# A change to a kernel

A Trainium2 kernel in raw Bass. Each change is traced through the code before it is run; then its result is given, and at the end why.

## The inputs

From the reference program:

~~~python
kernel_name = 'mk_conv_preact_d4_conv_nchw16_r4_77368a'
~~~

The reference program's inputs, by name, type and shape:

~~~text
x: float32 [8, 16, 128, 128]
L0_conv_w_experts: float32 [3, 16, 16, 3, 3]
L0_conv_bias: float32 [16]
L0_conv_fc_w: float32 [3, 16]
L0_conv_fc_b: float32 [3]
L1_conv_weight: float32 [16, 1, 3, 3]
L3_conv_w1: float32 [64, 128]
L3_conv_w2: float32 [64, 64]
L3_conv_w3: float32 [64, 64]
L3_conv_w4: float32 [64, 64]
L3_conv_w5: float32 [64, 64]
~~~

## The kernel

This version passes the check below. Parts that the changes do not touch are left out, as marked.

~~~python
from contextlib import ExitStack
import numpy as np
import concourse.bass as bass
from concourse import mybir
F32 = mybir.dt.float32
F32R = mybir.dt.float32r
ALU = mybir.AluOpType
ACT = mybir.ActivationFunctionType
AX = mybir.AxisListType
B, C, H, W = 8, 16, 128, 128
R = 8
K = H // R
P = R * C
N = K * W
Q = 4
KB = K // Q
CH = KB * W
EXPERTS = 3
HID = 64
M = P // 32
BOX = 17
RAD = BOX // 2
PITCH = W + BOX
EPS = 1e-5
WIN = 2 * R * C // 4
ORDER = (0, 2, 1, 3)
LAYERS = 4
CONSTS = {}
# ... lines 29 to 48 left out
        at, cols = 0, []
# ... lines 50 to 57 left out
def build(nc, x, w_experts, conv_bias, fc_w, fc_b, w_depth, w1, w2, w3, w4, w5, con_early, con_channel, con_late, out):
    with ExitStack() as ctx:
        def sb(name, shape, dtype=F32):
            return ctx.enter_context(nc.sbuf_tensor(name, shape, dtype))
        def pb(name, shape):
            return ctx.enter_context(nc.psum_tensor(name, shape, F32))
        def sem(name):
            return ctx.enter_context(nc.semaphore(name))
        def const(name, rows=None):
            table, at, n = CONSTS[name]
            return tables[table][0:rows or tables[table].shape[0], at:at + n]
# ... lines 69 to 71 left out
        y2 = sb("y2", [P, K * PITCH + BOX])
# ... lines 73 to 85 left out
        NAT = 4 * P
        CHANNEL = con_channel.shape[1]
        LATE = con_late.shape[1]
# ... lines 89 to 112 left out
        st = [stat[:, k, 7:9] for k in range(4)]
# ... lines 114 to 122 left out
        psm = pb("psm", [P, 512])
# ... lines 124 to 128 left out
        zeroed = sem("zeroed")
# ... lines 130 to 132 left out
        stat_step = [sem(f"stat_step{k}") for k in range(4)]
        sums_mm = [sem(f"sums_mm{k}") for k in range(4)]
        norm_step = [sem(f"norm_step{k}") for k in range(4)]
        y0_written = sem("y0_written")
        y1_written = sem("y1_written")
        y2_written = sem("y2_written")
        y3_written = sem("y3_written")
        y3_edges = sem("y3_edges")
        y2_scaled = sem("y2_scaled")
        box_rows = sem("box_rows")
# ... lines 143 to 149 left out
        conv_mm = [sem(f"conv_mm{k}") for k in range(3)]
# ... lines 151 to 166 left out
        ov = out.rearrange("b c (k r) w -> b r c k w", r=R)
        def sample(i, j=None):
            if j is None:
                return xs[:, bass.ds(i * N, N)]
            return xs[:, bass.ds(i * N + j * CH, CH)]
        def blocks(t, j):
            return t[:, j * KB:(j + 1) * KB, :]
        def own_rows(t, c):
            return t[:, 1 + c * KB:1 + (c + 1) * KB, :]
        STAT = Q + 5
        NORM = 2
        ROUTE = 6
        MIX = 5
        SPREAD = 5
        WIN0 = 14 * 16
        WIN1 = 12 * 16
        LOAD = 16
        STACK = 10 * 16
        Y0 = 8
        def zn(j, q, l, m):
            return j * (Q * LAYERS * M) + (q * LAYERS + l) * M + m + 1
        def clips(j, q):
            return (1, 3) if isinstance(j, int) and (j == B - 1 or j == B - 2 and q == 0) else ()
        def carried(j, q):
            return isinstance(j, int) and j == B - 1 and q < Q - 1
# ... lines 192 to 195 left out
        def clip_n(j, q, l, m):
            return steps(j, q, l, m, clips)
# ... lines 198 to 201 left out
        def elus(l):
            return g_last if l == LAYERS - 1 else g
        def has(i):
            return not isinstance(i, int) or 0 <= i < B
        def part_before(t, p):
            if p:
                return t - 1, p - 1
            return None if isinstance(t, int) and t == 1 else (t - 2, Q - 1)
        def rounds(eng, one):
            one(1)
            with eng.Fori(2, B - 3) as t:
                one(t)
            for t in range(B - 3, B + 1):
                one(t)
        def spread(eng, i):
            eng.wait_ge(mix_step, i * MIX + MIX)
            if not (isinstance(i, int) and i == 0):
                eng.wait_ge(conv_mm[0], 2 * i)
            mixed = wmix[:, 0, :].rearrange("p (o a b) -> p a b o", a=3, b=3)
            mask = const("tap_mask").rearrange("p (a r) -> p a r", a=3)
            for kh in range(3):
                part = tpart[:, kh - 1, :, :] if kh else t0[:, :, :]
                eng.tensor_tensor(
                    part.rearrange("p b (r o) -> p b r o", o=C),
                    mixed[:, kh, :, :].unsqueeze(2).to_broadcast([P, 3, 2, C]),
                    mask[:, kh, :].unsqueeze(1).unsqueeze(3).to_broadcast([P, 3, 2, C]), ALU.mult).then_inc(spread_step, 1)
            eng.wait_ge(spread_step, i * SPREAD + 2)
            eng.tensor_tensor(t0[:, :, :], t0[:, :, :], tpart[:, 0, :, :], ALU.add).then_inc(spread_step, 1)
            eng.wait_ge(spread_step, i * SPREAD + 4)
            eng.tensor_tensor(t0[:, :, :], t0[:, :, :], tpart[:, 1, :, :], ALU.add).then_inc(spread_step, 1)
# ... lines 232 to 242 left out
        def windows0(eng, i, halves, last):
            for h in halves:
                eng.wait_ge(y0_written, Y0 * i + Y0 // 2 * (h + 1))
                for dst, rows in around(y0, win0, h, False):
                    eng.dma_start(dst, rows).then_inc(win0_in, 16)
                dst, rows = ((win0[1][3 * C:4 * C, K - 1:K], y0[6 * C:7 * C, K - 1:K]) if h else
                             (win0[0][0:C, 0:1], y0[C:2 * C, 0:1]))
                eng.dma_start(dst, rows).then_inc(win0_in, 16)
            if last:
                for h in range(2):
                    for dst, rows in around(y0, win0, h, True):
                        eng.dma_start(dst, rows).then_inc(win0_in, 16)
        def windows1(eng, i, halves, last):
            for h in halves:
                eng.wait_ge(y1_written, 2 * i + h + 1)
                for dst, rows in around(y1, win1, h, False):
                    eng.dma_start(dst, rows).then_inc(win1_in, 16)
            if last:
                for h in range(2):
                    for dst, rows in around(y1, win1, h, True):
                        eng.dma_start(dst, rows).then_inc(win1_in, 16)
        def stacks(eng, i, h):
            eng.wait_ge(near_rows, Q * i + 2 * h + 2)
            if not (isinstance(i, int) and i == 0):
                eng.nop(nofuse=True)
                eng.wait_ge(z_mm, zn(i - 1, 2 * h + 1, 0, M - 1))
                eng.nop(nofuse=True)
            lo, hi = h * K // 2, (h + 1) * K // 2
            up, down = max(lo, 1), max(lo - 1, 0)
            for m in range(M):
                a, b = max(2 * m - 1, 0), min(2 * m + 3, R)
                at = C * (a - 2 * m + 1)
                eng.dma_start(stack[m][at:at + C * (b - a), lo:hi], near_sum[C * a:C * b, lo:hi]).then_inc(stack_in[h], 16)
                eng.dma_start(stack[m][4 * C:6 * C, lo:hi], y3[2 * C * m:2 * C * m + 2 * C, lo:hi, 1:W + 1]).then_inc(stack_in[h], 16)
            eng.dma_start(stack[0][0:C, up:hi], near_sum[7 * C:P, up - 1:hi - 1]).then_inc(stack_in[h], 16)
            eng.dma_start(stack[3][3 * C:4 * C, down:hi - 1], near_sum[0:C, down + 1:hi]).then_inc(stack_in[h], 16)
        block = ctx.enter_context(nc.Block())
        @block.sync
        def _(sp):
            def load(i):
                sp.dma_start(xs[:, bass.ds(i * N, N)].rearrange("p (k w) -> p k w", w=W), xv[i]).then_inc(x_loaded, 16)
            load(0)
            sp.dma_start(tables[0], con_early).then_inc(s_early, 16)
            def store(j):
                sp.wait_ge(out_evac, Q * j + Q)
                sp.dma_start(ov[j] if isinstance(j, int) else ov[bass.ds(j, 1)].rearrange("b r c k w -> (b r) c k w"),
                             xs[:, bass.ds(j * N, N)].rearrange("p (k w) -> p k w", w=W)).then_inc(out_stored, 16)
            def one(t):
                if has(t - 2):
                    store(t - 2)
                if has(t + 1):
                    sp.wait_ge(conv_mm[1], 2 * (t + 1))
                    sp.nop(nofuse=True)
                    windows1(sp, t + 1, range(2), True)
                if has(t + 2):
                    sp.wait_ge(conv_mm[0], 2 * (t + 2))
                    sp.nop(nofuse=True)
                    windows0(sp, t + 2, range(2), True)
                if has(t):
                    stacks(sp, t, 0)
                    stacks(sp, t, 1)
            sp.dma_start(tables[2], con_late).then_inc(s_late, 16)
            sp.wait_ge(x_loaded, LOAD)
            load(1)
            sp.wait_ge(zeroed, N_ZEROED)
            windows0(sp, 0, (0,), False)
            sp.wait_ge(x_loaded, LOAD * 2)
            load(2)
            windows1(sp, 0, (0,), False)
            sp.wait_ge(conv_mm[0], 2)
            windows0(sp, 1, range(2), True)
            sp.wait_ge(x_loaded, LOAD * 3)
            load(3)
            sp.wait_ge(conv_mm[1], 2)
            windows1(sp, 1, range(2), True)
            sp.wait_ge(conv_mm[0], 4)
            windows0(sp, 2, range(2), True)
            stacks(sp, 0, 0)
            stacks(sp, 0, 1)
            for i in range(4, B):
                sp.wait_ge(x_loaded, LOAD * i)
                load(i)
            rounds(sp, one)
            store(B - 1)
            sp.wait_ge(out_stored, B * LOAD)
        @block.gpsimd
        def _(pool):
            pool.memset(wnat[:, :, :], 0.0).then_inc(zeroed, 1)
            pool.memset(w5T[:, :, :], 0.0).then_inc(zeroed, 1)
            pool.memset(win1[0][:, 0, :], 0.0).then_inc(zeroed, 1)
            pool.memset(win1[1][:, K - 1, :], 0.0).then_inc(zeroed, 1)
            for at in (0, W + 1):
                pool.memset(y1[:, :, at:at + 1], 0.0).then_inc(zeroed, 1)
            pool.memset(y2[:, :], 0.0).then_inc(zeroed, 1)
            pool.memset(box_sum[:, 0, :], 0.0).then_inc(zeroed, 1)
            pool.memset(box_sum[:, K + 1, :], 0.0).then_inc(zeroed, 1)
            pool.memset(stack[0][:, 0, :], 0.0).then_inc(zeroed, 1)
            pool.memset(stack[3][:, K - 1, :], 0.0).then_inc(zeroed, 1)
            pool.wait_ge(zeroed, N_ZEROED)
            pool.wait_ge(s_early, 16)
            def scales(i, k):
                pool.wait_ge(stat_step[k], i * STAT + STAT)
                pool.tensor_tensor(st[k][:, 0:1], nv[k][:, 1:2], const("neg_half"), ALU.pow).then_inc(norm_step[k], 1)
                pool.wait_ge(norm_step[k], i * NORM + 1)
                pool.nop(nofuse=True)
                pool.tensor_scalar(st[k][:, 1:2], gs[k][:, 0:1], st[k][:, 0:1], -1.0, ALU.mult, ALU.mult).then_inc(norm_step[k], 1)
            def mix(i):
                n = MIX * i
                src = [wc[:, e, :, :].rearrange("p o t -> p (o t)") for e in range(EXPERTS)]
                pool.wait_ge(route_step, i * ROUTE + ROUTE)
                pool.nop(nofuse=True)
                pool.tensor_scalar(wmix[:, 0, :], src[0], route[:, 0:1], None, ALU.mult).then_inc(mix_step, 1)
                for e in range(1, EXPERTS):
                    if e > 1:
                        pool.wait_ge(mix_step, n + 2 * e - 1)
                        pool.nop(nofuse=True)
                    pool.tensor_scalar(wmix[:, 1, :], src[e], route[:, e:e + 1], None, ALU.mult).then_inc(mix_step, 1)
                    pool.wait_ge(mix_step, n + 2 * e)
                    pool.tensor_tensor(wmix[:, 0, :], wmix[:, 0, :], wmix[:, 1, :], ALU.add).then_inc(mix_step, 1)
            def normal2(i, c):
                if c == 0:
                    pool.wait_ge(norm_step[2], i * NORM + NORM)
                    if not (isinstance(i, int) and i == 0):
                        pool.wait_ge(box_rows, Q * i)
                rows = y2[:, BOX:BOX + K * PITCH].rearrange("p (k w) -> p k w", w=PITCH)[:, c * KB:(c + 1) * KB, 0:W]
                one, two = (st[2][:, n:n + 1].unsqueeze(2).to_broadcast([P, KB, W]) for n in range(2))
                pool.tensor_tensor(rows, sample(i, c).rearrange("p (k w) -> p k w", w=W), one, ALU.mult).then_inc(y2_scaled, 1)
                pool.wait_ge(y2_scaled, Q * i + c + 1)
                pool.tensor_tensor(rows, rows, two, ALU.add).then_inc(y2_written, 1)
            def edges3(i):
                pool.wait_ge(conv_mm[2], Q * i + Q)
                pool.nop(nofuse=True)
                for at in (0, W + 1):
                    pool.memset(y3[:, :, at:at + 1], 0.0).then_inc(y3_edges, 1)
            def near_sums(i, c):
                if c == 0:
                    for h in range(2):
                        pool.wait_ge(stack_in[h], STACK * i)
                pool.wait_ge(y3_edges, 2 * i + 2)
                pool.wait_ge(y3_written, 2 * i + c // 2 + 1)
                y, o = blocks(y3, c), blocks(near_sum, c)
                pool.tensor_tensor(o, y[:, :, 0:W], y[:, :, 1:W + 1], ALU.add).then_inc(near_pairs_done, 1)
                pool.wait_ge(near_pairs_done, Q * i + c - 1)
                if isinstance(i, int) and i == 0 and c == 2:
                    pool.wait_ge(near_rows, 2)
                pool.tensor_tensor(o, o, y[:, :, 2:W + 2], ALU.add).then_inc(near_rows, 1)
            def one(t):
                if has(t + 1):
                    scales(t + 1, 1)
                if has(t + 2):
                    mix(t + 2)
                    spread(pool, t + 2)
                if has(t):
                    edges3(t)
                    scales(t, 3)
                    for c in range(Q):
                        near_sums(t, c)
                if has(t + 3):
                    scales(t + 3, 0)
                if has(t + 1):
                    scales(t + 1, 2)
                    for c in range(Q):
                        normal2(t + 1, c)
            scales(0, 0)
            mix(0)
            spread(pool, 0)
            scales(0, 1)
            scales(1, 0)
            mix(1)
            spread(pool, 1)
            scales(0, 2)
            for c in range(Q):
                normal2(0, c)
            scales(1, 1)
            edges3(0)
            scales(0, 3)
            for c in range(2, Q):
                near_sums(0, c)
            scales(2, 0)
            mix(2)
            spread(pool, 2)
            scales(1, 2)
# ... lines 425 to 429 left out
        def _(act):
# ... lines 431 to 437 left out
            for p in range(2):
                act.dma_start(w1raw[p * HID:(p + 1) * HID, :], w1).then_inc(s_weights, 16)
                act.dma_start(w5raw[:, p, :], w5).then_inc(s_weights, 16)
            act.wait_ge(zeroed, 1)
            for p in range(2):
                for l, w in enumerate((w2, w3, w4)):
                    act.dma_start(wnat[p * HID:(p + 1) * HID, 1 + l, p * HID:(p + 1) * HID], w).then_inc(s_weights, 16)
            def normal0(i, c):
                if c == 0:
                    act.wait_ge(norm_step[0], i * NORM + NORM)
                    if not (isinstance(i, int) and i == 0):
                        act.wait_ge(win0_in, WIN0 * i)
                act.activation(blocks(y0, c)[:, :, 1:W + 1], sample(i, c).rearrange("p (k w) -> p k w", w=W), ACT.Identity,
                               bias=st[0][:, 1:2], scale=st[0][:, 0:1]).then_inc(y0_written, 1)
                if c % 2:
                    rows = slice((c - 1) * KB, (c + 1) * KB)
                    act.wait_ge(y0_written, Y0 * i + 2 * c)
                    act.copy(y0[:, rows, 0:1], y0[:, rows, 2:3]).then_inc(y0_written, 1)
                    act.copy(y0[:, rows, W + 1:W + 2], y0[:, rows, W - 1:W]).then_inc(y0_written, 1)
            def normal1(i, half):
                if half == 0:
                    act.wait_ge(norm_step[1], i * NORM + NORM)
                    if not (isinstance(i, int) and i == 0):
                        act.wait_ge(win1_in, WIN1 * i)
                rows = slice(half * K // 2, (half + 1) * K // 2)
                act.activation(y1[:, rows, 1:W + 1], sample(i).rearrange("p (k w) -> p k w", w=W)[:, rows, :], ACT.Abs,
                               bias=st[1][:, 1:2], scale=st[1][:, 0:1]).then_inc(y1_written, 1)
            def softmax_exp(i):
                act.wait_ge(route_step, i * ROUTE + 4)
                act.activation(ex[:, 0:EXPERTS], logit[:, :], ACT.Exp, bias=nmax[:, 0:1],
                               accum_out=ex[:, EXPERTS:EXPERTS + 1]).then_inc(route_exp, 1)
            def elu(j, q, l):
                def relu(m):
                    act.wait_ge(z_mm, zn(j, q, l, m))
                    act.activation(u[:, m, :], pz[:, m, :], ACT.Relu, scale=-1.0, bias=0.0).then_inc(relu_done, 1)
                def exp(m):
                    if m in clips(j, q):
                        act.wait_ge(clip_done, clip_n(j, q, l, m))
                        act.activation(u[:, m, :], u[:, m, :], ACT.Exp).then_inc(exp_done, 1)
                    else:
                        act.wait_ge(relu_done, relu_n(j, q, l, m))
                        act.activation(u[:, m, :], u[:, m, :], ACT.Exp, scale=-1.0).then_inc(exp_done, 1)
                if clips(j, q):
                    relu(0)
                    exp(0)
                    exp(1)
                    relu(2)
                    exp(2)
                    exp(3)
                else:
                    relu(0)
                    for m in range(1, M):
                        relu(m)
                        exp(m - 1)
                    exp(M - 1)
            def one(t):
                for p in range(4):
                    for l in range(LAYERS):
                        at = 4 * p + l
                        elu(t - 1, p, l)
                        if has(t + 1):
                            if at in (4, 5):
                                normal1(t + 1, at - 4)
                        if has(t + 2):
                            if at == 5:
                                softmax_exp(t + 2)
                            if at in (6, 7, 8, 9):
                                normal0(t + 2, at - 6)
# ... lines 506 to 508 left out
            windows0(act, 0, (1,), True)
            normal1(0, 0)
            normal1(0, 1)
            windows1(act, 0, (1,), True)
            for c in range(Q):
                normal0(1, c)
            softmax_exp(1)
            normal1(1, 0)
            normal1(1, 1)
            for c in range(Q):
                normal0(2, c)
            softmax_exp(2)
            rounds(act, one)
        @block.tensor
        def _(pe):
            def group_sums(i, k):
                pe.wait_ge(stat_step[k], i * STAT + Q + 2)
                last = pe.matmul(psm[:, 16 * k:16 * k + 2], const("group"), ms[k][:, :], start=True, stop=True)
                if k == 0:
                    last = pe.matmul(psm[:, 2:3], const("chan"), ms[k][:, 0:1], start=True, stop=True)
                last.then_inc(sums_mm[k], 1)
            def logits(i):
                pe.wait_ge(route_step, i * ROUTE + 2)
                pe.matmul(psm[:, 8:8 + EXPERTS], const("ones", C), fcp[:, :], start=True, stop=True).then_inc(logits_mm, 1)
            def box_band(i, c, d):
                if d == 0:
                    if c >= 2:
                        pe.wait_ge(conv_evac[2], Q * i + c - 1)
                    elif has(i + 1):
                        pe.wait_ge(conv_evac[0], Q * (i + 1) + c + 3)
                    else:
                        pe.wait_ge(conv_evac[1], Q * i + Q)
                    if isinstance(i, int) and i == 0 and c == 0:
                        pe.wait_ge(matrices, 1)
                    pe.wait_ge(box_rows, Q * i + c + 1)
                if d == 2 and c < Q - 1:
                    pe.wait_ge(box_rows, Q * i + c + 2)
                mm = pe.matmul(pc[:, c % 2, :], box_mat[:, d, :], box_sum[:, c * KB + d:(c + 1) * KB + d, RAD:RAD + W],
                               start=d == 0, stop=d == 2)
                if d == 2:
                    mm.then_inc(conv_mm[2], 1)
            def conv_taps(i, k, n, taps):
                if taps[0] == 0:
                    if n:
                        pe.wait_ge(conv_evac[k], Q * i + 2)
                    elif k == 1:
                        if isinstance(i, int) and i == 0:
                            pe.wait_ge(conv_evac[0], Q)
                            pe.wait_ge(setup_dve, SETUP_DVE)
                        else:
                            pe.wait_ge(conv_evac[2], Q * i)
                        pe.wait_ge(win1_in, WIN1 * i + WIN1)
                    else:
                        if not (isinstance(i, int) and i == 0):
                            pe.wait_ge(conv_evac[1], Q * i)
                        pe.wait_ge(spread_step, SPREAD * i + SPREAD)
                        pe.wait_ge(win0_in, WIN0 * i + WIN0)
                    pe.nop(nofuse=True)
                mat, win = (t1, win1) if k else (t0, win0)
                for kw in taps:
                    for m in range(4):
                        for h in range(2):
                            rows = slice((m + h) % 2 * WIN, (m + h) % 2 * WIN + WIN)
                            last = pe.matmul(pc[2 * C * m:2 * C * m + 2 * C, h, :], mat[rows, kw, :],
                                             blocks(win[m // 2], n + 2 * h)[rows, :, kw:kw + W], start=kw == 0, stop=kw == 2)
                if taps[-1] == 2:
                    last.then_inc(conv_mm[k], 1)
            def layer(j, q, l):
                top, bottom = slice(0, HID), slice(HID, P)
# ... lines 578 to 594 left out
            def last_layer(j, q):
                pe.wait_ge(g_written, zn(j, q, LAYERS - 1, M - 1))
                for m in range(M):
                    last = pe.matmul(po[32 * m:32 * m + 32, :], w5T[:, m % 2, :], elus(LAYERS - 1)[:, m, :],
                                     start=True, stop=True)
                last.then_inc(out_mm, 1)
            def one(t):
                for p in range(4):
                    for l in range(LAYERS):
                        at = 4 * p + l
                        layer(t - 1, p, l)
                        if l == 0 and part_before(t, p):
                            last_layer(*part_before(t, p))
                        if has(t):
                            if at == 9:
                                group_sums(t, 3)
                            if at == 2:
                                box_band(t, 0, 0)
                                box_band(t, 0, 1)
                            if at == 3:
                                box_band(t, 0, 2)
                                box_band(t, 1, 0)
                            if at == 4:
                                box_band(t, 1, 1)
                            if at == 5:
                                box_band(t, 1, 2)
                                box_band(t, 2, 0)
                            if at == 6:
                                box_band(t, 2, 1)
                                box_band(t, 2, 2)
                            if at == 7:
                                box_band(t, 3, 0)
                                box_band(t, 3, 1)
                            if at == 8:
                                box_band(t, 3, 2)
                        if has(t + 1):
                            if at == 0:
                                conv_taps(t + 1, 0, 1, (2,))
                            if at == 3:
                                group_sums(t + 1, 1)
                            if at == 9:
                                conv_taps(t + 1, 1, 0, (0, 1))
                            if at == 10:
                                conv_taps(t + 1, 1, 0, (2,))
                            if at == 11:
                                conv_taps(t + 1, 1, 1, (0, 1))
                            if at == 12:
                                conv_taps(t + 1, 1, 1, (2,))
                            if at == 14:
                                group_sums(t + 1, 2)
                        if has(t + 3) and at == 10:
                            group_sums(t + 3, 0)
                        if has(t + 2):
                            if at == 4:
                                logits(t + 2)
                            if at == 13:
                                conv_taps(t + 2, 0, 0, (0, 1))
                            if at == 14:
                                conv_taps(t + 2, 0, 0, (2,))
                            if at == 15:
                                conv_taps(t + 2, 0, 1, (0, 1))
            def spread_channels():
                pe.wait_ge(s_channel, 16 * N_CHANNEL_DMA)
                pe.matmul(pc[:, 0, 0:EXPERTS * C * 9], const("spread", C), wc_in[:, :, :].rearrange("c n t -> c (n t)"),
                          start=True, stop=True)
                pe.matmul(pc[:, 0, 500:509], const("spread", C), wd_in[:, :], start=True, stop=True)
                pe.matmul(pc[:, 0, 510:511], const("spread", C), bias_in[:, :], start=True, stop=True)
                pe.matmul(pc[:, 0, 440:440 + EXPERTS], const("ones", 1), fcb_in[:, :], start=True, stop=True).then_inc(setup_pe, 1)
# ... lines 663 to 672 left out
            logits(0)
            conv_taps(0, 0, 0, range(3))
            conv_taps(0, 0, 1, range(3))
            group_sums(0, 1)
            group_sums(1, 0)
            logits(1)
            conv_taps(0, 1, 0, range(3))
            conv_taps(0, 1, 1, range(3))
            group_sums(0, 2)
            conv_taps(1, 0, 0, range(3))
# ... lines 683 to 688 left out
                for d in range(3):
                    box_band(0, c, d)
            group_sums(0, 3)
            group_sums(2, 0)
            logits(2)
            conv_taps(1, 1, 0, range(3))
            conv_taps(1, 1, 1, range(3))
            group_sums(1, 2)
            conv_taps(2, 0, 0, range(3))
            conv_taps(2, 0, 1, (0, 1))
            group_sums(3, 0)
            rounds(pe, one)
            last_layer(B - 1, Q - 1)
        @block.vector
        def _(dve):
            def setup_natural():
                dve.wait_ge(s_weights, 16 * N_WEIGHT_DMA)
                dve.wait_ge(zeroed, 2)
                dve.tensor_reduce(w1eff[:, :], w1raw[:, :].rearrange("p (c e) -> p c e", e=8), AX.X, ALU.add).then_inc(setup_dve, 1)
                dve.wait_ge(setup_dve, 1)
                for p in range(2):
# ... lines 710 to 730 left out
            def setup_depthwise():
                dve.wait_ge(s_late, 16)
                for kh in range(3):
                    for kw in range(3):
                        if kh:
                            dve.wait_ge(setup_dve, 4 + 3 * kh + kw)
                            dve.scalar_tensor_tensor(out=t1[:, kw, :], in0=const(f"tap{kh}"), scalar=wd[:, 3 * kh + kw:3 * kh + kw + 1],
                                                     in1=t1[:, kw, :], op0=ALU.mult, op1=ALU.add).then_inc(setup_dve, 1)
                        else:
                            dve.tensor_scalar(t1[:, kw, :], const("tap0"), wd[:, kw:kw + 1], None, ALU.mult).then_inc(setup_dve, 1)
            def chunk_stats(i, k, c):
                if k == 0:
                    if c == 0:
                        dve.wait_ge(x_loaded, LOAD * i + LOAD)
                else:
                    dve.wait_ge(conv_evac[k - 1], Q * i + (ORDER.index(c) if k < 3 else c) + 1)
                dve.nop(nofuse=True)
                dve.bn_stats(bn[k][:, c, :], sample(i, c)).then_inc(stat_step[k], 1)
            def merge_stats(i, k):
                dve.wait_ge(stat_step[k], i * STAT + Q)
                dve.nop(nofuse=True)
                dve.bn_aggr(ms[k][:, :], bn[k][:, :, :].rearrange("p q s -> p (q s)")).then_inc(stat_step[k], 1)
                dve.wait_ge(stat_step[k], i * STAT + Q + 1)
                dve.scalar_tensor_tensor(out=ms[k][:, 1:2], in0=ms[k][:, 0:1], scalar=ms[k][:, 0:1], in1=ms[k][:, 1:2],
                                         op0=ALU.mult, op1=ALU.add).then_inc(stat_step[k], 1)
            def group_var(i, k):
                n = 3 if k == 0 else 2
                dve.wait_ge(sums_mm[k], i + 1)
                dve.tensor_copy(gs[k][:, 0:n], psm[:, 16 * k:16 * k + n]).then_inc(stat_step[k], 1)
                dve.wait_ge(stat_step[k], i * STAT + Q + 3)
                dve.scalar_tensor_tensor(out=nv[k][:, 0:1], in0=gs[k][:, 0:1], scalar=gs[k][:, 0:1], in1=gs[k][:, 1:2],
                                         op0=ALU.mult, op1=ALU.subtract).then_inc(stat_step[k], 1)
                dve.wait_ge(stat_step[k], i * STAT + Q + 4)
                dve.tensor_scalar(nv[k][:, 1:2], nv[k][:, 0:1], -1.0, EPS, ALU.mult, ALU.add).then_inc(stat_step[k], 1)
            def pool_features(i):
                dve.wait_ge(norm_step[0], i * NORM + NORM)
                dve.tensor_scalar(pooled[:, :], gs[0][0:C, 2:3], st[0][0:C, 0:1], st[0][0:C, 1:2], ALU.mult, ALU.add).then_inc(route_step, 1)
                dve.wait_ge(route_step, i * ROUTE + 1)
                dve.tensor_scalar(fcp[:, :], fcT[:, :], pooled[:, 0:1], None, ALU.mult).then_inc(route_step, 1)
            def softmax_in(i):
                dve.wait_ge(logits_mm, i + 1)
                dve.tensor_tensor(logit[:, :], psm[:, 8:8 + EXPERTS], fcb[:, :], ALU.add).then_inc(route_step, 1)
                dve.wait_ge(route_step, i * ROUTE + 3)
                dve.tensor_reduce(nmax[:, :], logit[:, :], AX.X, ALU.max, negate=True).then_inc(route_step, 1)
            def route_out(i):
                dve.wait_ge(route_exp, i + 1)
                dve.reciprocal(nmax[:, :], ex[:, EXPERTS:EXPERTS + 1]).then_inc(route_step, 1)
                dve.wait_ge(route_step, i * ROUTE + 5)
                dve.tensor_scalar(route[:, :], ex[:, 0:EXPERTS], nmax[:, 0:1], None, ALU.mult).then_inc(route_step, 1)
            def evacuate(i, k, c):
                if k < 2:
                    dve.wait_ge(conv_mm[k], 2 * i + c % 2 + 1)
                    o = pc[:, c // 2, :]
                else:
                    dve.wait_ge(conv_mm[k], Q * i + c + 1)
                    o = pc[:, c % 2, :]
                if k == 0:
                    ins = dve.scalar_tensor_tensor(out=sample(i, c), in0=o, scalar=bias0[:, 0:1], in1=sample(i, c),
                                                   op0=ALU.add, op1=ALU.add)
                elif k == 1:
                    ins = dve.tensor_tensor(sample(i, c), o, sample(i, c), ALU.add)
                else:
                    ins = dve.scalar_tensor_tensor(out=sample(i, c), in0=o, scalar=1.0 / (BOX * BOX), in1=sample(i, c),
                                                   op0=ALU.mult, op1=ALU.add)
                ins.then_inc(conv_evac[k], 1)
            def elu(j, q, l):
                def clip(m):
                    dve.wait_ge(z_mm, zn(j, q, l, m))
                    dve.tensor_scalar(u[:, m, :], pz[:, m, :], 0.0, None, ALU.min).then_inc(clip_done, 1)
                def join(l, m, q=q):
                    dve.wait_ge(exp_done, zn(j, q, l, m))
                    dve.scalar_tensor_tensor(out=elus(l)[:, m, :], in0=u[:, m, :], scalar=-1.0, in1=pz[:, m, :],
                                             op0=ALU.add, op1=ALU.max).then_inc(g_written, 1)
                if not clips(j, q):
                    for m in range(M):
                        join(l, m)
                    return
                if l > 0:
                    join(l - 1, 3)
                elif q > 0 and carried(j, q - 1):
                    join(LAYERS - 1, 3, q - 1)
                clip(1)
                join(l, 0)
                join(l, 1)
                clip(3)
                join(l, 2)
                if l == LAYERS - 1 and not carried(j, q):
                    join(l, 3)
            def output(j, q):
                dve.wait_ge(out_mm, Q * j + q + 1)
                dve.tensor_tensor(sample(j, q), po[:, :], sample(j, q), ALU.add).then_inc(out_evac, 1)
            def box_scan(i, c):
                if c == 0:
                    if not (isinstance(i, int) and i == 0):
                        dve.wait_ge(conv_mm[2], Q * i)
                        for h in range(2):
                            dve.wait_ge(stack_in[h], STACK * i)
                dve.wait_ge(y2_written, Q * i + c + 1)
                n = KB * PITCH
                dve.tensor_tensor_scan(own_rows(box_sum, c).rearrange("p k w -> p (k w)"), y2[:, c * n + BOX:(c + 1) * n + BOX],
                                       y2[:, c * n:(c + 1) * n], 0.0, ALU.add, ALU.subtract).then_inc(box_rows, 1)
            def normal3(i, h):
                if h == 0:
                    dve.wait_ge(norm_step[3], i * NORM + NORM)
                rows = slice(h * K // 2, (h + 1) * K // 2)
                dve.tensor_scalar(y3[:, rows, 1:W + 1], sample(i).rearrange("p (k w) -> p k w", w=W)[:, rows, :], st[3][:, 0:1],
                                  st[3][:, 1:2], ALU.mult, ALU.add).then_inc(y3_written, 1)
            def near_first():
                normal3(0, 0)
                normal3(0, 1)
                dve.wait_ge(y3_edges, 2)
                dve.wait_ge(y3_written, 2)
                for c in range(2):
                    y, o = blocks(y3, c), blocks(near_sum, c)
                    dve.tensor_tensor(o, y[:, :, 0:W], y[:, :, 1:W + 1], ALU.add).then_inc(near_pairs_first, 1)
                    dve.wait_ge(near_pairs_first, c + 1)
                    dve.tensor_tensor(o, o, y[:, :, 2:W + 2], ALU.add).then_inc(near_rows, 1)
            def one(t):
                for p in range(4):
                    for l in range(LAYERS):
                        at = 4 * p + l
                        elu(t - 1, p, l)
                        if l == 0 and part_before(t, p):
                            output(*part_before(t, p))
                        if has(t + 1):
                            if at == 0:
                                evacuate(t + 1, 0, 1)
                                evacuate(t + 1, 0, 3)
                            if at == 1:
                                chunk_stats(t + 1, 1, 1)
                            if at == 2:
                                chunk_stats(t + 1, 1, 3)
                                merge_stats(t + 1, 1)
                            if at == 3:
                                group_var(t + 1, 1)
                            if at == 10:
                                evacuate(t + 1, 1, 0)
# ... lines 868 to 903 left out
                            if at in (10, 11):
                                normal3(t, at - 10)
                        if has(t + 2):
                            if at == 3:
                                pool_features(t + 2)
                            if at == 4:
                                softmax_in(t + 2)
                            if at == 6:
                                route_out(t + 2)
                            if at == 14:
                                evacuate(t + 2, 0, 0)
# ... lines 915 to 918 left out
                        if has(t + 3):
# ... lines 920 to 926 left out
                            if at == 12:
                                group_var(t + 3, 0)
            def evacuate_pair(i, k, n):
                for c in (n, n + 2):
                    evacuate(i, k, c)
            def stats_of(i, k, chunks):
                for c in chunks:
                    chunk_stats(i, k, c)
# ... lines 935 to 945 left out
            for d, side in enumerate(("above", "own", "below")):
                last = dve.tensor_copy(box_mat[:, d, :], const(f"box_{side}"))
            last.then_inc(matrices, 1)
            evacuate_pair(0, 0, 0)
            stats_of(0, 1, (0, 2))
            evacuate_pair(0, 0, 1)
            stats_of(0, 1, (1, 3))
            merge_stats(0, 1)
            group_var(0, 1)
            stats_of(1, 0, range(Q))
            merge_stats(1, 0)
            group_var(1, 0)
            pool_features(1)
            softmax_in(1)
            evacuate_pair(0, 1, 0)
            stats_of(0, 2, (0, 2))
            evacuate_pair(0, 1, 1)
            stats_of(0, 2, (1, 3))
            merge_stats(0, 2)
            route_out(1)
            group_var(0, 2)
            evacuate_pair(1, 0, 0)
            stats_of(1, 1, (0, 2))
            box_scan(0, 0)
            box_scan(0, 1)
            evacuate_pair(1, 0, 1)
            box_scan(0, 2)
# ... lines 973 to 984 left out
            merge_stats(0, 3)
            group_var(0, 3)
            near_first()
            stats_of(2, 0, range(Q))
            merge_stats(2, 0)
            group_var(2, 0)
            pool_features(2)
            softmax_in(2)
            evacuate_pair(1, 1, 0)
            stats_of(1, 2, (0, 2))
            evacuate_pair(1, 1, 1)
            stats_of(1, 2, (1, 3))
            merge_stats(1, 2)
            route_out(2)
            group_var(1, 2)
            evacuate_pair(2, 0, 0)
            stats_of(2, 1, (0, 2))
            stats_of(3, 0, range(Q))
            merge_stats(3, 0)
            group_var(3, 0)
            rounds(dve, one)
            output(B - 1, Q - 1)
SETUP_DVE = 6 + 9
N_ZEROED = 11
N_CHANNEL_DMA = 6
N_WEIGHT_DMA = 4 + 6
_INS = ["x", "L0_conv_w_experts", "L0_conv_bias", "L0_conv_fc_w", "L0_conv_fc_b", "L1_conv_weight",
        "L3_conv_w1", "L3_conv_w2", "L3_conv_w3", "L3_conv_w4", "L3_conv_w5"]
def kernel(**inputs):
# ... lines 1014 to 1019 left out
    for name, a in given.items():
        arrays[f"in_{name}_dram"] = a
        args.append(nc.dram_tensor(f"in_{name}_dram", a.shape, mybir.dt.from_np(a.dtype), kind="ExternalInput").ap())
    args.append(nc.dram_tensor("out_0_dram", (B, C, H, W), F32, kind="ExternalOutput").ap())
# ... lines 1024 to 1027 left out
~~~

## The check

Each version is built for the chip and then run in the instruction-level simulator with its race detector on. The run must end, and the outputs must be finite and agree with the reference within bounds. A version can fail by a data race, a semaphore race, a deadlock, NaN or inf, wrong values, a read of memory that it has not written, or a refusal by the build. The simulator fills memory that was never written with NaN and refuses most reads of bytes that still belong to an earlier tile.

## Change 1, to the kernel above

~~~diff
--- before.py
+++ after.py
@@ -308,17 +308,12 @@
             windows0(sp, 0, (0,), False)
             sp.wait_ge(x_loaded, LOAD * 2)
             load(2)
-            windows1(sp, 0, (0,), False)
-            sp.wait_ge(conv_mm[0], 2)
-            windows0(sp, 1, range(2), True)
+            windows1(sp, 0, range(2), True)
             sp.wait_ge(x_loaded, LOAD * 3)
             load(3)
-            sp.wait_ge(conv_mm[1], 2)
-            windows1(sp, 1, range(2), True)
             sp.wait_ge(conv_mm[0], 4)
             windows0(sp, 2, range(2), True)
             stacks(sp, 0, 0)
-            stacks(sp, 0, 1)
             for i in range(4, B):
                 sp.wait_ge(x_loaded, LOAD * i)
                 load(i)
@@ -406,10 +401,11 @@
             scales(0, 0)
             mix(0)
             spread(pool, 0)
+            scales(1, 0)
             scales(0, 1)
-            scales(1, 0)
             mix(1)
             spread(pool, 1)
+            scales(2, 0)
             scales(0, 2)
             for c in range(Q):
                 normal2(0, c)
@@ -418,7 +414,6 @@
             scales(0, 3)
             for c in range(2, Q):
                 near_sums(0, c)
-            scales(2, 0)
             mix(2)
             spread(pool, 2)
             scales(1, 2)
@@ -491,13 +486,14 @@
                         exp(m - 1)
                     exp(M - 1)
             def one(t):
+                first = isinstance(t, int) and t == 1
                 for p in range(4):
                     for l in range(LAYERS):
                         at = 4 * p + l
                         elu(t - 1, p, l)
                         if has(t + 1):
-                            if at in (4, 5):
-                                normal1(t + 1, at - 4)
+                            if at - first in (4, 5):
+                                normal1(t + 1, at - first - 4)
                         if has(t + 2):
                             if at == 5:
                                 softmax_exp(t + 2)
@@ -509,15 +505,19 @@
             windows0(act, 0, (1,), True)
             normal1(0, 0)
             normal1(0, 1)
-            windows1(act, 0, (1,), True)
+            softmax_exp(1)
             for c in range(Q):
                 normal0(1, c)
-            softmax_exp(1)
+            act.wait_ge(conv_mm[0], 2)
+            windows0(act, 1, range(2), True)
+            softmax_exp(2)
+            for c in range(Q):
+                normal0(2, c)
             normal1(1, 0)
             normal1(1, 1)
-            for c in range(Q):
-                normal0(2, c)
-            softmax_exp(2)
+            act.wait_ge(conv_mm[1], 2)
+            windows1(act, 1, range(2), True)
+            stacks(act, 0, 1)
             rounds(act, one)
         @block.tensor
         def _(pe):
@@ -599,6 +599,7 @@
                                      start=True, stop=True)
                 last.then_inc(out_mm, 1)
             def one(t):
+                first = isinstance(t, int) and t == 1
                 for p in range(4):
                     for l in range(LAYERS):
                         at = 4 * p + l
@@ -628,9 +629,11 @@
                             if at == 8:
                                 box_band(t, 3, 2)
                         if has(t + 1):
-                            if at == 0:
+                            if first and at < 2:
+                                conv_taps(t + 1, 0, at, range(3))
+                            elif at == 0:
                                 conv_taps(t + 1, 0, 1, (2,))
-                            if at == 3:
+                            if at == 3 + first:
                                 group_sums(t + 1, 1)
                             if at == 9:
                                 conv_taps(t + 1, 1, 0, (0, 1))
@@ -673,9 +676,11 @@
             logits(0)
             conv_taps(0, 0, 0, range(3))
             conv_taps(0, 0, 1, range(3))
+            group_sums(1, 0)
             group_sums(0, 1)
-            group_sums(1, 0)
             logits(1)
+            group_sums(2, 0)
+            logits(2)
             conv_taps(0, 1, 0, range(3))
             conv_taps(0, 1, 1, range(3))
             group_sums(0, 2)
@@ -689,13 +694,9 @@
                 for d in range(3):
                     box_band(0, c, d)
             group_sums(0, 3)
-            group_sums(2, 0)
-            logits(2)
             conv_taps(1, 1, 0, range(3))
             conv_taps(1, 1, 1, range(3))
             group_sums(1, 2)
-            conv_taps(2, 0, 0, range(3))
-            conv_taps(2, 0, 1, (0, 1))
             group_sums(3, 0)
             rounds(pe, one)
             last_layer(B - 1, Q - 1)
@@ -846,6 +847,7 @@
                     dve.wait_ge(near_pairs_first, c + 1)
                     dve.tensor_tensor(o, o, y[:, :, 2:W + 2], ALU.add).then_inc(near_rows, 1)
             def one(t):
+                first = isinstance(t, int) and t == 1
                 for p in range(4):
                     for l in range(LAYERS):
                         at = 4 * p + l
@@ -853,15 +855,21 @@
                         if l == 0 and part_before(t, p):
                             output(*part_before(t, p))
                         if has(t + 1):
-                            if at == 0:
+                            if first and at < 2:
+                                evacuate(t + 1, 0, at)
+                                evacuate(t + 1, 0, at + 2)
+                            elif at == 0:
                                 evacuate(t + 1, 0, 1)
                                 evacuate(t + 1, 0, 3)
-                            if at == 1:
+                            if first and at == 2:
+                                chunk_stats(t + 1, 1, 0)
+                                chunk_stats(t + 1, 1, 2)
+                            if at == 1 + 2 * first:
                                 chunk_stats(t + 1, 1, 1)
-                            if at == 2:
+                            if at == 2 + first:
                                 chunk_stats(t + 1, 1, 3)
                                 merge_stats(t + 1, 1)
-                            if at == 3:
+                            if at == 3 + first:
                                 group_var(t + 1, 1)
                             if at == 10:
                                 evacuate(t + 1, 1, 0)
@@ -946,23 +954,28 @@
             for d, side in enumerate(("above", "own", "below")):
                 last = dve.tensor_copy(box_mat[:, d, :], const(f"box_{side}"))
             last.then_inc(matrices, 1)
+            stats_of(1, 0, range(Q))
+            merge_stats(1, 0)
             evacuate_pair(0, 0, 0)
             stats_of(0, 1, (0, 2))
             evacuate_pair(0, 0, 1)
             stats_of(0, 1, (1, 3))
             merge_stats(0, 1)
+            group_var(1, 0)
             group_var(0, 1)
-            stats_of(1, 0, range(Q))
-            merge_stats(1, 0)
-            group_var(1, 0)
             pool_features(1)
             softmax_in(1)
+            stats_of(2, 0, range(Q))
+            merge_stats(2, 0)
+            route_out(1)
+            group_var(2, 0)
+            pool_features(2)
+            softmax_in(2)
             evacuate_pair(0, 1, 0)
             stats_of(0, 2, (0, 2))
             evacuate_pair(0, 1, 1)
             stats_of(0, 2, (1, 3))
             merge_stats(0, 2)
-            route_out(1)
             group_var(0, 2)
             evacuate_pair(1, 0, 0)
             stats_of(1, 1, (0, 2))
@@ -985,22 +998,15 @@
             merge_stats(0, 3)
             group_var(0, 3)
             near_first()
-            stats_of(2, 0, range(Q))
-            merge_stats(2, 0)
-            group_var(2, 0)
-            pool_features(2)
-            softmax_in(2)
+            route_out(2)
             evacuate_pair(1, 1, 0)
             stats_of(1, 2, (0, 2))
             evacuate_pair(1, 1, 1)
             stats_of(1, 2, (1, 3))
             merge_stats(1, 2)
-            route_out(2)
-            group_var(1, 2)
-            evacuate_pair(2, 0, 0)
-            stats_of(2, 1, (0, 2))
             stats_of(3, 0, range(Q))
             merge_stats(3, 0)
+            group_var(1, 2)
             group_var(3, 0)
             rounds(dve, one)
             output(B - 1, Q - 1)
~~~

### Trace

1. The diff, in order.
   - Sync queue: `windows1(sp, 0, range(2), True)` takes over both halves and the seams of sample 0. `windows0(sp,1)`, `windows1(sp,1)`, `stacks(sp,0,1)` and two `conv_mm` waits leave it.
   - Pool queue: `scales(1, 0)` precedes `scales(0, 1)`. `scales(2, 0)` moves from after `near_sums(0, ...)` to right after `spread(pool, 1)`. It touches `st[0]`, `norm_step[0]`.
   - Scalar queue: `softmax_exp(1)` moves before the four `normal0(1, c)`. `windows0(act,1)`, `windows1(act,1)` and `stacks(act,0,1)` arrive with their waits. `normal1(2)` shifts one slot at t=1.
   - Tensor queue: at t=1, `conv_taps(2,0,...)` goes in slots 0 and 1, and `group_sums(2,1)` in slot 4. In the prologue `group_sums(1,0)`, `group_sums(2,0)` and `logits(2)` come earlier. They touch `psm` columns 0:3, 8:11, 16:18.
   - Vector queue: statistics and routing of samples 1 and 2 come earlier; `evacuate(2,0,...)` and its statistics go into t=1; `merge_stats(3,0)` precedes `group_var(1,2)`.

2. Sync and scalar window moves. Does any `win0_in` count mix samples? `windows0(act,1)` starts after `conv_mm[0] >= 2`, and those matmuls waited for `win0_in >= WIN0` = 224, so sample 0 is complete. `windows0(sp,2)` waits `conv_mm[0] >= 4`, reached only after `win0_in >= 448`. The boundary counts are exact.

3. `win1_in`. All transfers of sample 0 are now on sync. `windows1(act,1)` waits `conv_mm[1] >= 2`, whose matmuls waited `win1_in >= 192`; `y1_written >= 3` and `>= 4` come from `normal1(1, 0)` and `normal1(1, 1)`, issued earlier on the same queue. The removed sync waits are replaced on the scalar queue. The seam lists inside `around` are left out.

4. `stacks(act, 0, 1)`. It waits `near_rows >= 4`: two increments from `near_first`, two from the pool's `near_sums(0, 2)` and `near_sums(0, 3)`. Can the scalar queue block its own suppliers there? The pool reaches them through `scales(0,2)`, `normal2`, `scales(1,1)`, `edges3(0)`, `scales(0,3)`; the matmuls of samples 0 and 1 and the vector statistics feed those. None needs a later scalar instruction, so no cycle arises here.

5. Startup order for deadlock. Vector: `merge_stats(1,0)`, evacuations of sample 0, `merge_stats(0,1)`, `group_var(1,0)`. Tensor: `group_sums(1,0)` needs `stat_step[0] >= 9+6 = 15`, which the merge gives. Pool `scales(1,0)` needs 18, given by `group_var(1,0)`. Then `group_var(0,1)` leads to `scales(0,1)` and `normal1(0)`. `softmax_exp(1)` needs `route_step >= 10`, from `softmax_in(1)`; `route_out(1)` needs `route_exp >= 2`. All of these advance.

6. Routing buffers. Does `softmax_in(2)` overwrite `logit` or `nmax` under the scalar read? `route_out(1)` precedes it and waited for the exp of sample 1. `fcp` is rewritten by `pool_features(2)` after `softmax_in(1)` waited `logits_mm >= 2`. `route` is rewritten by `route_out(2)` after `near_first`, which waited `y3_edges >= 2`; the pool issues those edges after `spread(pool,1)`, which waits on `mix(1)`'s increments. These reads are covered.

7. `st[0]` at `scales(1, 0)`. Earlier readers are `normal0(0, c)` and `pool_features(0)`. `stat_step[0] = 18` is reached after the vector queue evacuated sample 0's first convolution. That convolution waited for `win0_in`, whose transfers waited for all of `y0_written` for sample 0. The overwrite is ordered.

8. `st[0]` at `scales(2, 0)`. The write is `pool.tensor_tensor(st[k][:, 0:1], ...)`, gated by `pool.wait_ge(stat_step[k], i * STAT + STAT)` = 27; the second write of `st[k][:, 1:2]` is gated by `norm_step[0] >= 5`. The reader is `normal0(1, c)`: `bias=st[0][:, 1:2], scale=st[0][:, 0:1]`, four scalar instructions. `st` is `[stat[:, k, 7:9] for k in range(4)]`, one pair per layer and not per sample, so the bytes are the same.
   What orders the read before the write? 27 comes from `group_var(2,0)`. Preceding it on the vector queue is `route_out(1)`, which waits `route_exp >= 2`, that is, `softmax_exp(1)`. That instruction now stands before `normal0(1, c)`, so it carries nothing about them. `pool_features(1)`, `softmax_in(1)` and `merge_stats(2,0)` do not wait for `y0_written`.

9. Could the tensor or pool side supply the edge? `group_sums(2,0)` follows `logits(1)` and `conv_taps(0,0,...)`, all sample 0 or routing. `conv_taps(1,0,...)`, which would need sample 1's windows, comes later. On the pool, `spread(pool,1)` waits `mix_step` and `conv_mm[0] >= 2`, which again is sample 0. No wait along these chains reaches `y0_written` 9 to 16.
   Before the change, `scales(2,0)` followed `group_var(2,0)`, itself after `evacuate_pair(1,0,...)`. That needed `conv_mm[0] >= 3`, hence sample 1's windows, hence all `normal0(1, c)`. The move drops this edge. The architecture page of the Trainium skill says that the engines run in parallel and synchronise only through semaphores, so the access pair is unordered.

10. `psm` bank. `psm` is [128, 512] fp32, one 2 KiB bank. `group_var(1,0)` reads columns 0:3 after `sums_mm[0] >= 2`. `group_sums(0,1)`, next on the tensor queue, needs only `stat_step[1] >= 6`, already given by `merge_stats(0,1)`. Its write to columns 16:18 is unordered with that read. The PSUM page of the Trainium skill states that a TensorE write and a VectorE read of one bank and quadrant at once collide, even at disjoint columns.
    The same shape appears with `group_var(1,2)` against `group_sums(3,0)`, since `merge_stats(3,0)` now precedes it, and at t=1 slot 4 with `group_var(2,1)` against `logits(3)`, whose `pool_features(3)` ran in slot 3. The printed former orders put each such matmul behind the preceding read.

11. Remaining t=1 hunks. `conv_taps(2,0,0)` waits `conv_evac[1] >= 8`, `spread_step >= 15` and `win0_in >= 672`; `evacuate(2,0,...)` in slots 0 and 1 waits 5 and 6 on `conv_mm[0]`. The second half waits `conv_evac[0] >= 10`, supplied by slot 0. These counts agree.

12. Weighing. No deadlock or count error emerged from the printed lines. Two kinds of unordered access did. The first met is the bank sharing of `psm` in step 10, followed by the overwrite of `st[0]` in steps 8 and 9, where no chain of waits separates `normal0(1, c)` from `scales(2, 0)`. Wrong values would depend on timing, while the missing order holds on every schedule. The forecast is a data race.

Verdict before the run: it fails with a data race (chance of passing: 6 in 100).

### Result

The version failed with a data race.

~~~text
PsumBankConflict: PSUM bank conflict (core 0): PE WRITE(psm) and the earlier DVE READ(psm) both use PSUM bank 7, partitions 0-31, and nothing orders them: the earlier instruction is DVE instruction #62 and engine PE is only synchronized with DVE instructions through #61.
Prior Instruction I-5614 : DVE TensorCopy wait:S[sums_mm0]>=2 out=[dt.float32@stat_set+2:[[36, 128], [1, 3]]] in=[dt.float32@psm_set:[[512, 128], [1, 3]]]  update:S[stat_step0]++1
Current Instruction I-2941 :  PE Matmult wait:S[stat_step1]>=6 out=[dt.float32@psm_set+16:[[512, 128], [1, 2]]] in=[dt.float32@stat_set+9:[[36, 128], [1, 2]], dt.float32@con0_set:[[391, 128], [1, 128]]] start_tensor_calc=True stop_tensor_calc=True tile_size=(128, 128) tile_position=(0, 0)  update:S[sums_mm1]++1
~~~

## Trying a fix

Step 10 found it: DVE #62, `group_var(1, 0)` waiting `sums_mm0` >= 2, reads `psm` while PE's `group_sums(0, 1)`, waiting only `stat_step1` >= 6, writes the bank. Both sibling pairs there, and steps 8 and 9's `st[0]` overwrite, need mending too.

~~~diff
--- before.py
+++ after.py
@@ -406,4 +406,5 @@
             mix(1)
             spread(pool, 1)
+            pool.wait_ge(y0_written, 2 * Y0)
             scales(2, 0)
             scales(0, 2)
@@ -913,5 +914,5 @@
                                 normal3(t, at - 10)
                         if has(t + 2):
-                            if at == 3:
+                            if at == 3 + first:
                                 pool_features(t + 2)
                             if at == 4:
@@ -961,6 +962,6 @@
             evacuate_pair(0, 0, 1)
             stats_of(0, 1, (1, 3))
+            group_var(1, 0)
             merge_stats(0, 1)
-            group_var(1, 0)
             group_var(0, 1)
             pool_features(1)
@@ -1006,6 +1007,6 @@
             merge_stats(1, 2)
             stats_of(3, 0, range(Q))
+            group_var(1, 2)
             merge_stats(3, 0)
-            group_var(1, 2)
             group_var(3, 0)
             rounds(dve, one)
~~~

Each of the three matmuls now waits for a count raised after the preceding `psm` read. The pool waits for `y0_written` >= 16, all eight increments of each of samples 0 and 1, before `scales(2, 0)`. Those increments need `scales(1, 0)`, `scales(0, 1)` and `softmax_exp(1)`, none of which needs `scales(2, 0)`, so no cycle appears. Left-out prologue and loop lines remain the main risk; a pass is likely. Chance of passing: 83 in 100.

The patched version passed the check.

The run confirms that the four hunks together pass; the patched version was not run on a chip. Only the third hunk, which puts `group_var(1, 0)` before `merge_stats(0, 1)`, answers the reported conflict; no run tested any hunk alone. The patch cures the faults with real order and keeps the early statistics. It gives up some overlap: `merge_stats(0, 1)` waits behind `group_var(1, 0)`, and `pool_features(3)` moves one slot. By the code, a wait on `stat_step[0]` >= 16 in front of `group_sums(0, 1)` would also order the reported pair, in place of the third hunk only.

## Why change 1 failed

The deciding rule is in the Trainium skill's PSUM page and the message: a TensorE write and a VectorE read of one bank and quadrant that nothing orders can collide, even at disjoint columns. The page reports error 1004 and mostly wrong read data when they overlap, so a run on a chip can go wrong; whether the two overlap there is not run.

Before the change, `group_sums(1, 0)` came second and waited for `stat_step[0]` >= 15, reached only after the read in `group_var(0, 1)`.

The trace in hindsight. The forecast was right. Step 10 decided it: it names the pair, the wait and the bank rule.

The recount agrees: 15 and 18 in step 5, 27 and 5 in step 8, 672 and 10 in step 11.

The failing run settles only the first pair of step 10. The other two pairs, `group_var(1,2)` against `group_sums(3,0)` and `group_var(2,1)` against `logits(3)`, follow from the code, as does the `st[0]` overwrite of steps 8 and 9; no run reported them. The patched version lacks all of them, and its pass does not show that each would have failed alone. Step 3 left `around` unseen.

To carry over. When steps of several samples are reordered on two queues that share one PSUM bank, check that each access is ordered, by its own wait or by a chain of earlier ones, against every access of the other engine to the same bank and quadrant, reads and writes alike and whatever the columns.
